# A change to a kernel

A Trainium2 kernel in raw Bass for eight cores. Each change is traced through the code before it is run; then its result is given, and at the end why.

## The inputs

From the reference program:

~~~python
kernel_name = 'mk_sandwich_d1_jaxref_1024_9f6f2f'
~~~

The reference program's inputs, by name, type and shape, before any split over the cores:

~~~text
L0_attn_x: float32 [8, 2048, 1024]
L0_attn_ln1_w: float32 [1024]
L0_attn_ln1_b: float32 [1024]
L0_attn_Wqk: float32 [256, 1024]
L0_attn_bqk: float32 [256]
L0_attn_Wv: float32 [2048, 1024]
L0_attn_bv: float32 [2048]
L0_attn_Wg: float32 [2048, 1024]
L0_attn_bg: float32 [2048]
L0_attn_Wo: float32 [1024, 2048]
L0_attn_bo: float32 [1024]
L0_attn_ln2_w: float32 [1024]
L0_attn_ln2_b: float32 [1024]
L0_attn_gamma: float32 [4, 256]
L0_attn_beta: float32 [4, 256]
L0_attn_pos_emb: float32 [65]
L0_ffn_W_fc: float32 [4096, 1024]
L0_ffn_b_fc: float32 [4096]
L0_ffn_A_fc: float32 [16, 1024]
L0_ffn_B_fc: float32 [4096, 16]
L0_ffn_W_proj: float32 [1024, 4096]
L0_ffn_b_proj: float32 [1024]
L0_ffn_A_proj: float32 [16, 4096]
L0_ffn_B_proj: float32 [1024, 16]
~~~

## The kernel

This version passes the check below. Parts that the changes do not touch are left out, as marked.

~~~python
import math
import numpy as np
import concourse.bass as bass
import concourse.mybir as mybir
from concourse.bass_utils import run_bass_kernel_spmd
F32 = mybir.dt.float32
BF16 = mybir.dt.bfloat16
AX = mybir.AxisListType.X
AF = mybir.ActivationFunctionType
OP = mybir.AluOpType
NCORES = 8
T = 2048
D = 1024
DQK = 256
E = 2048
FF = 4096
G = 64
NT = T // 128
ND = D // 128
NF = FF // 128
EPS = 1e-5
PI = math.pi
INV2PI = 1.0 / (2.0 * PI)
PI_LO = float(np.nextafter(np.float32(np.pi), np.float32(0.0)))
LORA_SCALING = 2.0
MAGIC = float(1.5 * 2 ** 23)
PORD = list(range(16, 20)) + list(range(24, 32)) + list(range(16)) + \
    list(range(20, 24))
HEAD_ORDER = (3, 0, 2, 1)
def proj_after(o1):
    return o1 >= 4 and o1 % 3 != 0
NP1 = sum(proj_after(o) for o in range(NF))
GATE_ORDER = [(g, k, e)
              for g, k in ((0, 0), (0, 1), (1, 0), (0, 2), (1, 1), (0, 3),
                           (1, 2), (1, 3), (2, 0), (2, 1), (2, 2), (2, 3),
                           (3, 0), (3, 1), (3, 2), (3, 3))
              for e in range(4)]
GATE_AT = {it: n for n, it in enumerate(GATE_ORDER)}
GATE_FILL = ((32, 34, 46), (46, 48, 59), (59, 61, 62), (62, 64, 64))
def gates_beside(k):
    if k == 0:
        return []
    return [(0, k - 1, e) for e in range(4)] + \
        ([(1, k - 2, e) for e in range(4)] if k > 1 else [])
def y_count(k, c):
    return c // 2 + 1 if k == 0 else 8 * k - 4 + c + 1
LN_STEPS = NT + 4
def ln_slots(i):
    return (0 if i < NT else 1 if i < NT + 2 else 2), (
        3 if i >= 4 else 2 if i >= 2 else 1)
class Count:
    def __init__(self):
        self.n = 0
    def up(self):
        self.n += 1
        return 1
def build_nc():
    nc = bass.Bass("TRN2", target_bir_lowering=False)
    dr = lambda name, shape, dt, kind: nc.dram_tensor(name, shape, dt, kind=kind).ap()
# ... lines 60 to 76 left out
    out_h = dr("out", [T, D], F32, "ExternalOutput")
    scr_q = nc.dram_tensor("scr_q", [2, 128], F32, kind="Internal").ap()
    x2_scr = nc.dram_tensor("scr_x2", [T, D], BF16, kind="Internal").ap()
    KB = 1024
    RU = 16512
    RW = RU + 64 * KB
    RY = RW + 64 * KB
    RX = RY + 32 * KB
    RS = RX + 16 * KB
    RC = RS + 16 * KB
    def at(name, cols, dt, offset):
        return nc.alloc_sbuf_tensor_at(name, [128, cols], dt, offset=offset)
    U = at("U", 32768, BF16, RU)
    H = at("H", 32768, BF16, RU)
    TAB = at("TAB", 32768, BF16, RU)
    ZX = at("ZX", 32768, BF16, RU)
    ANG = at("ANG", 16384, F32, RU)
    TABv = TAB[:, :].rearrange("p (k s c) -> p k s c", k=4, s=16)
    ANGv = ANG[:, :].rearrange("p (k s c) -> p k s c", k=4, s=8)
    TURN = ANGv[:, :, 2, :]
    RND = ANGv[:, :, 3, :]
    M1 = TABv[:, 0:2, 15, :]
    M2 = TABv[:, 2:4, 15, :]
    def u_at(k, ei):
        return U[:, (k * 16 + ei) * 512:(k * 16 + ei + 1) * 512]
    def zx_at(t):
        i = t % 8
        o = ((i // 2) * 16 + 11 + 2 * (i % 2)) * 512
        return ZX[:, o:o + 1024]
    V = at("V", 8192, BF16, RW)
    WA = at("WA", 4096, BF16, RW + 16 * KB)
    WC = at("WC", 4096, BF16, RW + 24 * KB)
    LKT = at("LKT", 4096, BF16, RW + 32 * KB)
    WB = at("WB", 4096, BF16, RW + 40 * KB)
    LQ = at("LQ", 4096, BF16, RW + 48 * KB)
    ATT = at("ATT", 2048, BF16, RW + 56 * KB)
    LINKV = at("LINKV", 1024, BF16, RW + 60 * KB)
    WQK = at("WQK", 2048, BF16, RW + 60 * KB)
    XB = [at("XB%d" % i, 1024, BF16, RW + o * KB)
          for i, o in enumerate((0, 2, 4, 58))]
    ZT = [at("ZT%d" % i, 1024, BF16, RW + o * KB)
          for i, o in enumerate((6, 8, 56))]
    OL = [at("OL%d" % i, 1024, BF16, RW + o * KB)
          for i, o in enumerate((10, 16))]
    Z2 = at("Z2", 2 * 1024, BF16, RW + 12 * KB)
    WF = WB
    WOL = at("WOL", 4096, BF16, RW + 32 * KB)
    WPJ = at("WPJ", 32 * 1024, BF16, RW)
    WPX = at("WPX", 4 * 1024, BF16, RX)
    WOX = at("WOX", 8 * 1024, BF16, RX)
    def wpj_at(f):
        if 20 <= f < 24:
            return WPX[:, (f - 20) * 1024:(f - 19) * 1024]
        return WPJ[:, f * 1024:(f + 1) * 1024]
    def wo_at(ei):
        if ei < 8:
            return WOX[:, ei * 1024:(ei + 1) * 1024]
        w = WC if ei < 12 else WOL
        return w[:, (ei % 4) * 1024:(ei % 4 + 1) * 1024]
    Y = at("Y", 16384, BF16, RY)
    OUT = at("OUT", 2 * 1024, F32, RY)
    X2T = at("X2T", 2 * 1024, BF16, RY + 8 * KB)
    def y_at(h, c, lo, n):
        o = (h * 8 + c) * 1024 + lo
        return Y[:, o:o + n]
    QK = at("QK", 2 * 1024, BF16, RX)
    UB = at("UB", 2 * 1024, BF16, RX + 4 * KB)
    LKF = at("LKF", 1024, BF16, RX + 8 * KB)
    QQ = at("QQ", 1024, BF16, RX + 10 * KB)
    QKK = at("QKK", 1024, BF16, RX + 12 * KB)
    SQ = at("SQ", 256, F32, RX + 14 * KB)
    BPJ = at("BPJ", 1024, BF16, RX + 8 * KB)
    APJ = at("APJ", 1024, BF16, RX + 10 * KB)
    BPJF = at("BPJF", 1024, F32, RX + 12 * KB)
    STG = at("STG", 4 * 1024, F32, RS)
    def stg_at(n):
        return STG[:, (n % 4) * 1024:(n % 4 + 1) * 1024]
    pos = [RC]
    def const(name, cols, dt):
        size = cols * (4 if dt == F32 else 2)
        t = at(name, cols, dt, pos[0])
        pos[0] += (size + 31) // 32 * 32
        return t
# ... lines 160 to 162 left out
    BRW = const("BRW", 1024, BF16)
    BV = at("BV", E, BF16, pos[0])
    BFCT = const("BFCT", 2048, BF16)
    AFC = const("AFC", 256, BF16)
    IDON = const("IDON", 256, BF16)
    IDENT = IDON[:, 0:128]
    ONES = IDON[:, 128:256]
    COLS = const("COLS", 146, F32)
    LN1W = COLS[:, 0:8]
    LN1B = COLS[:, 8:16]
    GAMT = COLS[:, 16:24]
    BETT = COLS[:, 24:32]
    BQK = COLS[:, 32:34]
    BGC = COLS[:, 34:50]
    BFCC = COLS[:, 50:82]
    BIAS64 = COLS[:, 82:146]
    PIDX = const("PIDX", 1, F32)
    FREQ = const("FREQ", 1, F32)
    HPI = const("HPI", 1, F32)
    EPSC = const("EPSC", 1, F32)
    E16 = const("E16", 1, F32)
    NE16 = const("NE16", 1, F32)
    PSC = const("PSC", 1, F32)
    ST6 = const("ST6", 4 * 12, F32)
    MV = const("MV", 2 * 8, F32)
    VR = const("VR", 2 * 4, F32)
    RV = const("RV", 2 * 4, F32)
    LA = const("LA", 2 * 4, F32)
    LB = const("LB", 2 * 4, F32)
    NM = const("NM", 2 * 4, F32)
    NHALF = const("NHALF", 4, F32)
    MXP = const("MXP", 64, F32)
    MXC = const("MXC", 2, F32)
    QS = const("QS", 8, F32)
    QS2 = const("QS2", 8, F32)
    FSC = at("FSC", 2 * 128, F32, RC + 4 * KB)
    T2P = at("T2P", 1024, BF16, RC)
    PP = [nc.alloc_psum_tensor("PP%d" % i, [128, 1024], F32) for i in range(4)]
    def ffn1_ps(h, o1):
        return PP[(o1 + 1) % 3 if h == 0 else o1 % 3]
    def bank(b):
        return PP[b // 2][:, (b % 2) * 512:(b % 2 + 1) * 512]
    sm = nc.alloc_semaphore
# ... lines 206 to 221 left out
    y2t_s = sm("z2_transposed")
    x2l_s = [sm("x2_tile0"), sm("x2_tile1")]
    ot_s = [sm("out_stored0"), sm("out_stored1")]
    idx_s = sm("iotas")
    turn_s = sm("turns")
    rs_s = sm("rsqrt_done")
    ms_s = sm("memsets")
    yTmm_s = sm("yT_mm")
    qkmm_s = sm("qk_mm")
    vmm_s = sm("v_mm")
    gmm_s = sm("gate_mm")
# ... lines 233 to 239 left out
    fmm_s = sm("ffn1_mm")
    t2mm_s = sm("lora2_mm")
    f2mm_s = sm("ffn2_mm")
    freq_s = sm("freqs")
    lns_s = sm("ln_sqrt")
    ab_s = sm("ln_bias")
    yev_s = sm("yT_out")
# ... lines 247 to 254 left out
    z2ev_s = sm("z2_out")
# ... lines 256 to 259 left out
    ofin_s = sm("ffn_ln_out")
    dv = sm("dve_step")
    ang_s = sm("angles")
    cosa_s = sm("cos_angles")
    xvar_s = sm("x_var")
    yd_s = sm("yT_out_vec")
    lnv_s = sm("ln_var")
    lnb_s = sm("ln_coefs")
    zdone_s = sm("z_tile")
    rope_s = sm("rope_done")
    lkev_s = sm("lkT_out")
# ... lines 271 to 278 left out
    out_s = sm("out_tile")
    with nc.Block() as block:
        @block.sync
        def _(sp):
            for n in range(NT):
                if n >= 4:
                    sp.wait_ge(zdone_s, n - 3)
                sp.dma_start(out=stg_at(n), in_=x_h[n * 128:(n + 1) * 128, :]
                             ).then_inc(stg_s[n % 4], 16)
            for i in range(64):
                if i < 4:
                    sp.wait_ge(zdone_s, 13 + i)
                else:
                    sp.wait_ge(mx_s, i - 3)
                src = wfc_h[i] if i < 32 else wpj_h[i - 32]
                sp.dma_start(out=stg_at(i), in_=src
                             ).then_inc(stg_s[i % 4], 16)
            def spread_max(r):
                sp.wait_ge(mxs_s, r + 1)
                sp.dma_start(out=scr_q[r:r + 1, :].rearrange("o p -> p o"),
                             in_=MXC[:, r:r + 1]).then_inc(qsc_s[r], 16)
                sp.wait_ge(qsc_s[r], 16)
                sp.dma_start(out=FSC[:, r * 128:(r + 1) * 128],
                             in_=scr_q[r:r + 1, :].broadcast_to([128, 128])
                             ).then_inc(qsc_s[r], 16)
            spread_max(0)
            sp.wait_ge(wo3_s, 16)
            for o1 in range(4):
                sp.wait_ge(mx_s, 61 + o1)
                sp.dma_start(out=stg_at(o1), in_=wfc_h[o1]
                             ).then_inc(stg_s[o1 % 4], 16)
            spread_max(1)
            order = [("f", o1) for o1 in range(4)]
            for o1 in range(4, NF):
                order.append(("f", o1))
                if proj_after(o1):
                    order.append(("p", sum(proj_after(o) for o in range(o1))))
            order += [("p", i) for i in range(NP1, NF)]
            order += [("f", NF + o1) for o1 in range(NF)]
            def transpose_z2(u):
                sp.wait_ge(z2ev_s, u + 1)
                if u:
                    sp.wait_ge(y2t_s, 16 * u)
                o = (u // 8) * 8192
                y3 = Y[:, o:o + 8192].rearrange("p (c k) -> p c k", c=8)
                sp.dma_start_transpose(
                    out=y3[:, :, (u % 8) * 128:(u % 8 + 1) * 128],
                    in_=Z2[:, (u % 2) * 1024:(u % 2 + 1) * 1024]
                ).then_inc(y2t_s, 16)
            for n in range(4, len(order)):
                if n == 8:
                    for u in range(13):
                        transpose_z2(u)
                if order[n - 1] in (("f", 7), ("f", 11), ("f", 15)):
                    transpose_z2(13 + order[n - 1][1] // 4 - 1)
                kind, i = order[n - 4]
                sp.wait_ge(q1_s if kind == "f" else q2_s, i + 1)
                kind, i = order[n]
                src = wfc_h[i % NF] if kind == "f" else wpj_h[PORD[i]]
                sp.dma_start(out=stg_at(n), in_=src
                             ).then_inc(stg_s[n % 4], 16)
        @block.gpsimd
        def _(g):
            def rstd(n, lo, hi):
                g.wait_ge(xvar_s, n + 1)
                g.tensor_tensor(out=RV[:, lo:hi], in0=VR[:, lo:hi],
                                in1=NHALF[:, 0:hi - lo], op=OP.pow
                                ).then_inc(rs_s, 1)
            def x_again(t):
                g.dma_start(out=XB[t % 4][:, :],
                            in_=x_h[t * 128:(t + 1) * 128, :]
                            ).then_inc(xb_s[t % 4], 16)
            g.iota(PIDX[:, :], [[1, 1]], channel_multiplier=1,
                   allow_small_or_imprecise_dtypes=True).then_inc(idx_s, 1)
            g.iota(RND, [[512, 4], [1, 512]], channel_multiplier=0,
                   allow_small_or_imprecise_dtypes=True).then_inc(idx_s, 1)
            g.memset(HPI[:, :], PI_LO / 2).then_inc(ms_s, 1)
            g.memset(EPSC[:, :], EPS).then_inc(ms_s, 1)
            g.memset(NHALF[:, :], -0.5).then_inc(ms_s, 1)
            for r in range(4):
                g.dma_start(out=BV[32 * r:32 * r + 1, :], in_=bv_h
# ... lines 360 to 407 left out
            g.dma_start(out=BFCT[:, :], in_=bfct_h).then_inc(bf_s, 16)
            for u in range(NT):
                xb = XB[u % 4][:, :]
                g.wait_ge(olnev_s, u + 1)
                g.wait_ge(xb_s[u % 4], 16 * (u // 4 + 1))
                g.tensor_tensor(out=xb, in0=xb, in1=OL[u % 2][:, :], op=OP.add
                                ).then_inc(x2_s, 1)
# ... lines 415 to 418 left out
                if 4 <= t < NT:
                    g.wait_ge(z2ev_s, t - 3)
                    g.wait_ge(st_s[t % 4], 16 * (t // 4))
                    x_again(t)
            g.wait_ge(womm_s, NT)
            g.dma_start(out=APJ[:, :], in_=apj_h).then_inc(late_s, 16)
            g.dma_start(out=BPJF[:, :], in_=bpj_h).then_inc(late_s, 16)
            for i in range(4):
                g.wait_ge(st_s[i], 16 * (NT // 4))
            g.wait_ge(fmm_s, NF)
            for t in range(NT + 2):
                if t >= 2:
                    u = t - 2
                    g.wait_ge(out_s, u + 1)
                    g.dma_start(out=out_h[u * 128:(u + 1) * 128, :],
                                in_=OUT[:, (u % 2) * 1024:(u % 2 + 1) * 1024]
                                ).then_inc(ot_s[u % 2], 16)
                if t < NT:
                    g.dma_start(out=X2T[:, (t % 2) * 1024:(t % 2 + 1) * 1024],
                                in_=x2_scr[t * 128:(t + 1) * 128, :]
                                ).then_inc(x2l_s[t % 2], 16)
            g.wait_ge(ot_s[0], 16 * 8)
            g.wait_ge(ot_s[1], 16 * 8)
        @block.tensor
        def _(pe):
            def lk_transpose(r):
                pe.wait_ge(rope_s, 4 * r + 1)
                for c2 in range(2):
                    if r < 3:
                        pe.wait_ge(yev_s, y_count(r + 1, 6 + c2))
                    elif c2 == 0:
                        pe.wait_ge(att_s, r)
                    else:
                        pe.wait_ge(lkev_s, 2 * r)
                    for tt in range(4):
                        m = pe.matmul(bank(6 + c2)[:, tt * 128:(tt + 1) * 128],
                                      LKF[:, c2 * 512 + tt * 128:
                                          c2 * 512 + (tt + 1) * 128],
                                      IDENT, start=True, stop=True)
                    m.then_inc(lktmm_s, 1)
            def scores(r):
                pe.wait_ge(rope_s, 4 * r + 3)
                pe.wait_ge(lkev_s, 2 * r + 1)
                for p in range(4):
                    for c2 in range(2):
                        m = pe.matmul(bank(6)[:, p * 128:(p + 1) * 128],
                                      QKK[:, c2 * 512 + p * 128:
                                          c2 * 512 + (p + 1) * 128],
                                      QQ[:, c2 * 512 + p * 128:
                                         c2 * 512 + (p + 1) * 128],
                                      start=c2 == 0, stop=c2 == 1)
                m.then_inc(scmm_s, 1)
# ... lines 471 to 508 left out
            def gate_chunk(gr, k):
                for e in range(4):
                    gate_item(gr, k, e)
            def linkv(gr):
                pe.wait_ge(vev_s, 16 * (gr + 1))
                if gr == 0:
                    pe.wait_ge(lkev_s, 8)
                for m2 in range(2):
                    for t in range(NT):
                        m = pe.matmul(bank(m2),
                                      LKT[:, t * DQK + m2 * 128:
                                          t * DQK + (m2 + 1) * 128],
                                      V[:, t * 512:(t + 1) * 512],
                                      start=t == 0, stop=t == NT - 1)
                    m.then_inc(lkvmm_s, 1)
# ... lines 524 to 571 left out
            def y_transpose0():
                for tt in range(4):
                    pe.wait_ge(zdone_s, tt + 1)
                    for c in range(ND):
                        m = pe.matmul(bank(c)[:, tt * 128:(tt + 1) * 128],
                                      zx_at(tt)[:, c * 128:(c + 1) * 128],
                                      IDENT, start=True, stop=True)
                        if tt == 3:
                            m.then_inc(yTmm_s, 1)
# ... lines 581 to 674 left out
            def lora1(h):
                for nh in range(2):
                    for c in range(ND):
                        for j in range(4):
                            m = pe.matmul(
                                PP[3][32 * j:32 * j + 32,
                                      nh * 512:(nh + 1) * 512],
                                AFC[:, c * 32:(c + 1) * 32],
                                y_at(h, c, nh * 512, 512),
                                start=c == 0, stop=c == ND - 1)
                m.then_inc(t1mm_s, 1)
# ... lines 686 to 719 left out
            def lora2(h):
# ... lines 721 to 732 left out
                m.then_inc(t2mm_s, 1)
            def ffn2_step(ps, i, f, first):
                for nh in range(2):
                    pe.matmul(ps[:, nh * 512:(nh + 1) * 512],
                              H[:, f * 1024 + i * 128:
                                f * 1024 + (i + 1) * 128],
                              wpj_at(f)[:, nh * 512:(nh + 1) * 512],
                              start=first, stop=False)
            def ffn2_end(ps, i):
                for nh in range(2):
                    m = pe.matmul(ps[:, nh * 512:(nh + 1) * 512],
                                  T2P[:, i * 128:(i + 1) * 128],
                                  BPJ[:, nh * 512:(nh + 1) * 512],
                                  start=False, stop=True)
                m.then_inc(f2mm_s, 1)
            pe.wait_ge(gt_s, 64)
            for t in range(5, NT):
# ... lines 750 to 767 left out
            for i in range(3, 8):
# ... lines 769 to 776 left out
                if i == 4:
                    pe.wait_ge(ofin_s, 4)
                    pe.wait_ge(y2t_s, 16 * NT)
                    lora1(1)
            for o1 in range(NF):
                ffn1(1, o1)
            pe.wait_ge(ofin_s, 8)
            lora2(1)
            for i in range(8):
                ps = PP[(i + 2) % 3]
                if i < 3:
                    pe.wait_ge(hev_s, 62 + i)
                else:
                    pe.wait_ge(ofin_s, 8 + i - 2)
                for f in range(NF):
                    ffn2_step(ps, i, f, f == 0)
                if i == 0:
                    pe.wait_ge(t2ev_s, 2)
                ffn2_end(ps, i)
        @block.scalar
        def _(a):
# ... lines 798 to 822 left out
            def v_out(gr, k):
                for tt in range(4):
                    n = 16 * gr + 4 * k + tt
                    a.wait_ge(vmm_s, n + 1)
                    t = 4 * k + tt
                    a.activation(out=V[:, t * 512:(t + 1) * 512],
                                 in_=bank(tt), func=AF.Silu
                                 ).then_inc(vev_s, 1)
            def gate_out(gr, k, e):
                n = GATE_AT[gr, k, e]
                a.wait_ge(gmm_s, n + 1)
                ei = 4 * gr + e
                a.activation(out=u_at(k, ei), in_=bank(4 + n % 2),
                             func=AF.Silu, bias=BGC[:, ei:ei + 1]
                             ).then_inc(gev_s, 1)
            def y_out(k, c):
                a.wait_ge(yTmm_s, 8 * k + c + 1)
                b = c if k == 0 else 4 + c % 4 if k == 1 else 6 + c % 2
                a.activation(out=y_at(k // 2, c, (k % 2) * 512, 512),
                             in_=bank(b), func=ident,
                             bias=LN1B[:, c:c + 1], scale=LN1W[:, c:c + 1]
                             ).then_inc(yev_s, 1)
            def qk_out(k):
                for qc in range(2):
                    a.wait_ge(qkmm_s, 2 * k + qc + 1)
                    q = (k % 2) * 1024 + qc * 512
                    a.activation(out=QK[:, q:q + 512], in_=bank(4 + qc),
                                 func=AF.Silu, bias=BQK[:, qc:qc + 1]
                                 ).then_inc(qkev_s, 1)
# ... lines 852 to 899 left out
            def ln_step(i):
                o = (i % 2) * 4
                lo, hi = ln_slots(i)
                a.wait_ge(lnv_s, i + 1)
                a.activation(out=LA[:, o + lo:o + hi], in_=RV[:, o + lo:o + hi],
                             func=AF.Sqrt).then_inc(lns_s, 1)
                a.wait_ge(lns_s, i + 1)
                for j in range(lo, hi):
                    a.activation(out=LB[:, o + j:o + j + 1],
                                 in_=NM[:, o + j:o + j + 1], func=ident,
                                 scale=LA[:, o + j:o + j + 1]
                                 ).then_inc(ab_s, k_ab.up())
                a.wait_ge(ab_s, k_ab.n)
                if 2 <= i <= NT + 1:
                    u = i - 2
                    if u >= 2:
                        a.wait_ge(x2_s, u - 1)
                    a.activation(out=OL[u % 2][:, :], in_=ZT[u % 3][:, :],
                                 func=ident, bias=LB[:, o + 1:o + 2],
                                 scale=LA[:, o + 1:o + 2]).then_inc(olnev_s, 1)
                if i < NT:
                    if i == 1:
                        a.wait_ge(pamm_s, 60)
                    a.activation(out=ZT[i % 3][:, :],
                                 in_=PP[i % 3][:, :], func=ident,
                                 bias=LB[:, o:o + 1], scale=LA[:, o:o + 1]
                                 ).then_inc(zev_s, 1)
                if i >= 4:
                    u = i - 4
                    if u >= 2:
                        a.wait_ge(y2t_s, 16 * (u - 1))
                    a.activation(out=Z2[:, (u % 2) * 1024:(u % 2 + 1) * 1024],
                                 in_=XB[u % 4][:, :],
                                 func=ident, bias=LB[:, o + 2:o + 3],
                                 scale=LA[:, o + 2:o + 3]).then_inc(z2ev_s, 1)
            def h_out(h, o1):
                n = h * NF + o1
                a.wait_ge(fmm_s, n + 1)
                ps = ffn1_ps(h, o1)
                a.activation(out=H[:, o1 * 1024:(o1 + 1) * 1024],
                             in_=ps[:, :], func=AF.Gelu,
                             bias=BFCC[:, o1:o1 + 1], scale=QS[:, 3:4]
                             ).then_inc(hev_s, 1)
            def lora1_out(h):
                a.wait_ge(t1mm_s, h + 1)
                a.activation(out=T1[:, :], in_=PP[3][:, :], func=ident,
                             scale=QS[:, 5:6]).then_inc(t1ev_s, 1)
            def lora2_out(h):
                a.wait_ge(t2mm_s, h + 1)
                a.activation(out=T2P[:, :], in_=PP[3][:, :], func=ident,
                             bias=E16[:, :], scale=QS2[:, 5:6]
                             ).then_inc(t2ev_s, 1)
            def final_out(t, ps):
                o = (t % 2) * 4
                a.wait_ge(lnv_s, LN_STEPS + t + 1)
                a.activation(out=LA[:, o + 3:o + 4], in_=RV[:, o:o + 1],
                             func=AF.Sqrt).then_inc(lns_s, 1)
                a.wait_ge(lnb_s, t + 1)
                if t >= 2:
                    a.wait_ge(ot_s[t % 2], 16 * (t // 2))
                a.activation(out=OUT[:, (t % 2) * 1024:(t % 2 + 1) * 1024],
                             in_=ps[:, :], func=ident, bias=LB[:, o:o + 1],
                             scale=LA[:, o:o + 1]).then_inc(ofin_s, 1)
            for i in range(NT):
                ln_step(i)
            a.wait_ge(qs_s, 1)
            lora1_out(0)
            ln_step(16)
            for o1 in range(NF):
                h_out(0, o1)
                if o1 in (1, 5, 9):
                    ln_step(17 + o1 // 4)
            a.wait_ge(qs_s, 3)
            a.wait_ge(late_s, 32)
            a.activation(out=BPJ[:, :], in_=BPJF[:, :], func=ident,
                         scale=PSC[:, :]).then_inc(bpj_s, 1)
            lora2_out(0)
            for t in range(8):
# ... lines 978 to 986 left out
        def _(v):
# ... lines 988 to 990 left out
            def stats(lo, hi, st, mv):
                v.bn_stats(out=ST6[:, st * 12:st * 12 + 6], in_=lo
                           ).then_inc(dv, k_dv.up())
                v.bn_stats(out=ST6[:, st * 12 + 6:st * 12 + 12], in_=hi
                           ).then_inc(dv, k_dv.up())
                v.wait_ge(dv, k_dv.n)
                v.bn_aggr(out=mv, in_=ST6[:, st * 12:st * 12 + 12]
                          ).then_inc(dv, k_dv.up())
            def stage_wait():
                n = staged[0]
                staged[0] += 1
                v.wait_ge(stg_s[n % 4], 16 * (n // 4 + 1))
                return stg_at(n)
            def x_stats(k, t0, t1, n, lo=0):
                par = k % 2
                mv3 = MV[:, par * 8:par * 8 + 8].rearrange(
                    "p (t s) -> p t s", s=2)
                for tt in range(t0, t1):
                    x = stage_wait()
                    stats(x[:, 0:512], x[:, 512:1024], tt, mv3[:, tt, :])
                if n is not None:
                    o = par * 4
                    v.wait_ge(dv, k_dv.n)
                    v.tensor_scalar(out=VR[:, o + lo:o + t1],
                                    in0=mv3[:, lo:t1, 1],
                                    scalar1=1.0 + EPS, scalar2=EPS * EPS,
                                    op0=OP.mult, op1=OP.add
                                    ).then_inc(xvar_s, 1)
# ... lines 1019 to 1031 left out
            def y_out0(c):
                v.wait_ge(yTmm_s, c + 1)
                v.tensor_scalar(out=y_at(0, c, 0, 512), in0=bank(c),
                                scalar1=LN1W[:, c:c + 1],
                                scalar2=LN1B[:, c:c + 1],
                                op0=OP.mult, op1=OP.add).then_inc(yd_s, 1)
            def angles():
                v.wait_ge(idx_s, 2)
                v.wait_ge(freq_s, 1)
                v.tensor_scalar(out=TURN, in0=RND, scalar1=FREQ[:, 0:1],
                                scalar2=INV2PI, op0=OP.mult, op1=OP.mult
                                ).then_inc(ang_s, 1)
                v.wait_ge(ang_s, 1)
                v.tensor_scalar(out=RND, in0=TURN, scalar1=MAGIC,
                                scalar2=MAGIC, op0=OP.add, op1=OP.subtract
                                ).then_inc(ang_s, 1)
            def cos_angles():
                v.wait_ge(turn_s, 1)
                v.scalar_tensor_tensor(out=RND, in0=TURN, scalar=0.25,
                                       in1=TURN, op0=OP.is_ge,
                                       op1=OP.subtract).then_inc(cosa_s, 1)
# ... lines 1053 to 1086 left out
            def lk_out(r):
                for c2 in range(2):
                    v.wait_ge(lktmm_s, 2 * r + c2 + 1)
                    v.tensor_copy(
                        out=LKT3[:, 4 * r:4 * r + 4, c2 * 128:(c2 + 1) * 128],
                        in_=bank(6 + c2).rearrange("p (t k) -> p t k", t=4)
                    ).then_inc(lkev_s, 1)
# ... lines 1094 to 1128 left out
            def gated(gr, k, e0):
                for e in (e0, e0 + 1):
                    n = 16 * gr + 4 * k + e
                    u = u_at(k, 4 * gr + e)
                    v.wait_ge(pamm_s, n + 1)
                    v.wait_ge(gev_s, GATE_AT[gr, k, e] + 1)
                    v.tensor_tensor(out=u, in0=bank(6 + n % 2), in1=u,
                                    op=OP.mult).then_inc(gt_s, 1)
# ... lines 1137 to 1159 left out
            def quantise(qsl, dst, done_s):
                w = stage_wait()
                v.tensor_scalar(out=w, in0=w, scalar1=qsl[:, 2:3],
                                scalar2=MAGIC, op0=OP.mult, op1=OP.add
                                ).then_inc(dv, k_dv.up())
                v.wait_ge(dv, k_dv.n)
                v.tensor_single_scalar(out=dst, in_=w, scalar=MAGIC,
                                       op=OP.subtract).then_inc(done_s, 1)
            def quant_fc(n):
                if n >= 4:
                    v.wait_ge(fmain_s, n - 3)
                quantise(QS, WF[:, (n % 4) * 1024:(n % 4 + 1) * 1024], q1_s)
            def quant_pj(i):
                if i == 0:
                    v.wait_ge(womm_s, NT)
                if i == 8:
                    v.wait_ge(olnev_s, NT)
                if i == 9:
                    v.wait_ge(z2ev_s, NT)
                    v.wait_ge(st_s[3], 16 * (NT // 4))
                if i == 12:
                    v.wait_ge(womm_s, NT)
                    v.wait_ge(y2t_s, 16 * NT)
                    for b in range(3):
                        v.wait_ge(st_s[b], 16 * (NT // 4))
                quantise(QS2, wpj_at(PORD[i]), q2_s)
            def ln_small(o, lo, hi, mv3):
                v.wait_ge(dv, k_dv.n)
                v.tensor_scalar(out=VR[:, o + lo:o + hi],
                                in0=mv3[:, lo:hi, 1], scalar1=1.0, scalar2=EPS,
                                op0=OP.mult, op1=OP.add
                                ).then_inc(dv, k_dv.up())
                v.tensor_single_scalar(out=NM[:, o + lo:o + hi],
                                       in_=mv3[:, lo:hi, 0], scalar=-1.0,
                                       op=OP.mult).then_inc(dv, k_dv.up())
                v.wait_ge(dv, k_dv.n)
                v.reciprocal(out=RV[:, o + lo:o + hi], in_=VR[:, o + lo:o + hi]
                             ).then_inc(lnv_s, 1)
            def ln_step(i):
                par = i % 2
                mv3 = MV[:, par * 8:par * 8 + 8].rearrange(
                    "p (t s) -> p t s", s=2)
                nx3 = MV[:, 8 - par * 8:16 - par * 8].rearrange(
                    "p (t s) -> p t s", s=2)
                if i < NT:
                    v.wait_ge(womm_s, i + 1)
                    ps = PP[i % 3]
                    stats(ps[:, 0:512], ps[:, 512:1024], 0, mv3[:, 0, :])
                ln_small(par * 4, *ln_slots(i), mv3)
                if 1 <= i <= NT:
                    u = i - 1
                    z = ZT[u % 3]
                    v.wait_ge(zev_s, u + 1)
                    v.tensor_mul(out=z[:, :], in0=z[:, :], in1=LN2W[:, :]
                                 ).then_inc(dv, k_dv.up())
                    v.wait_ge(dv, k_dv.n)
                    v.tensor_add(out=z[:, :], in0=z[:, :], in1=LN2B[:, :]
                                 ).then_inc(dv, k_dv.up())
                    v.wait_ge(dv, k_dv.n)
                    stats(z[:, 0:512], z[:, 512:1024], 1, nx3[:, 1, :])
                if 3 <= i <= NT + 2:
                    u = i - 3
                    xb = XB[u % 4]
                    v.wait_ge(x2_s, u + 1)
                    stats(xb[:, 0:512], xb[:, 512:1024], 2, nx3[:, 2, :])
            def final(t, ps):
                o = (t % 2) * 4
                mv = MV[:, (t % 2) * 8:(t % 2) * 8 + 2]
                v.wait_ge(f2mm_s, t + 1)
                stats(ps[:, 0:512], ps[:, 512:1024], 0, mv)
                v.wait_ge(dv, k_dv.n)
                v.scalar_tensor_tensor(
                    out=VR[:, o:o + 1], in0=mv[:, 1:2], scalar=QS2[:, 4:5],
                    in1=EPSC[:, :], op0=OP.mult, op1=OP.add
                ).then_inc(dv, k_dv.up())
                v.wait_ge(dv, k_dv.n)
                v.reciprocal(out=RV[:, o:o + 1], in_=VR[:, o:o + 1]
                             ).then_inc(lnv_s, 1)
                v.wait_ge(lns_s, LN_STEPS + t + 1)
                v.tensor_tensor(out=LA[:, o:o + 1], in0=LA[:, o + 3:o + 4],
                                in1=QS2[:, 3:4], op=OP.mult
                                ).then_inc(dv, k_dv.up())
                v.wait_ge(dv, k_dv.n)
                v.scalar_tensor_tensor(
                    out=LB[:, o:o + 1], in0=mv[:, 0:1], scalar=-1.0,
                    in1=LA[:, o:o + 1], op0=OP.mult, op1=OP.mult
                ).then_inc(lnb_s, 1)
            def final_add(t):
                ou = OUT[:, (t % 2) * 1024:(t % 2 + 1) * 1024]
                v.wait_ge(ofin_s, t + 1)
                v.wait_ge(x2l_s[t % 2], 16 * (t // 2 + 1))
                v.tensor_add(out=ou, in0=ou,
                             in1=X2T[:, (t % 2) * 1024:(t % 2 + 1) * 1024]
                             ).then_inc(out_s, 1)
            angles()
            x_stats(0, 0, 2, 0)
            x_stats(0, 2, 3, None)
# ... lines 1257 to 1263 left out
            v.tensor_single_scalar(out=E16[:, :], in_=PIDX[:, :], scalar=16.0,
                                   op=OP.is_equal).then_inc(dv, k_dv.up())
            v.wait_ge(dv, k_dv.n)
            v.tensor_scalar(out=NE16[:, :], in0=E16[:, :], scalar1=-1.0,
                            scalar2=1.0, op0=OP.mult, op1=OP.add
                            ).then_inc(dv, k_dv.up())
            v.wait_ge(ms_s, 4)
            x_stats(1, 0, 2, None)
# ... lines 1272 to 1321 left out
                out=PSC[:, :], in0=E16[:, :], scalar=QS2[:, 2:3],
                in1=NE16[:, :], op0=OP.mult, op1=OP.add
            ).then_inc(qs_s, 1)
            for i in range(8, NT + 1):
                ln_step(i)
            n_pj = 0
            for o1 in range(4, NF):
                quant_fc(o1)
                if o1 in (5, 9, 13):
                    ln_step(17 + o1 // 4 - 1)
                if proj_after(o1):
                    quant_pj(n_pj)
                    n_pj += 1
# ... lines 1335 to 1353 left out
    def by_group(w):
        wt = np.asarray(w).T.reshape(8, 128, 4, 512)
        return ct(wt.transpose(2, 1, 0, 3).reshape(4, 128, 4096))
# ... lines 1357 to 1404 left out
def kernel(**inputs):
    in_maps = _prep_inputs(inputs)
    nc = build_nc()
    res = run_bass_kernel_spmd(nc, in_maps, core_ids=list(range(NCORES)))
    out = np.stack([np.asarray(r["out"]) for r in res.results], axis=0)
    return out.astype(np.float32)
~~~

## The check

Each version is built for the chip and then run in the instruction-level simulator with its race detector on. The run must end, and the outputs must be finite and agree with the reference within bounds. A version can fail by a data race, a semaphore race, a deadlock, NaN or inf, wrong values, a read of memory that it has not written, or a refusal by the build. The simulator fills memory that was never written with NaN and refuses most reads of bytes that still belong to an earlier tile.

## Change 1, to the kernel above

~~~diff
--- before.py
+++ after.py
@@ -24,12 +24,13 @@
 PI_LO = float(np.nextafter(np.float32(np.pi), np.float32(0.0)))
 LORA_SCALING = 2.0
 MAGIC = float(1.5 * 2 ** 23)
-PORD = list(range(16, 20)) + list(range(24, 32)) + list(range(16)) + \
-    list(range(20, 24))
+PORD = list(range(24, 28)) + list(range(16, 20)) + list(range(28, 32)) + \
+    list(range(16)) + list(range(20, 24))
 HEAD_ORDER = (3, 0, 2, 1)
 def proj_after(o1):
-    return o1 >= 4 and o1 % 3 != 0
-NP1 = sum(proj_after(o) for o in range(NF))
+    return o1 >= 8 and o1 % 3 != 0
+NP0 = 4
+NP1 = NP0 + sum(proj_after(o) for o in range(NF))
 GATE_ORDER = [(g, k, e)
               for g, k in ((0, 0), (0, 1), (1, 0), (0, 2), (1, 1), (0, 3),
                            (1, 2), (1, 3), (2, 0), (2, 1), (2, 2), (2, 3),
@@ -45,6 +46,7 @@
 def y_count(k, c):
     return c // 2 + 1 if k == 0 else 8 * k - 4 + c + 1
 LN_STEPS = NT + 4
+LN_ACT = NT + 1
 def ln_slots(i):
     return (0 if i < NT else 1 if i < NT + 2 else 2), (
         3 if i >= 4 else 2 if i >= 2 else 1)
@@ -222,10 +224,12 @@
     y2t_s = sm("z2_transposed")
     x2l_s = [sm("x2_tile0"), sm("x2_tile1")]
     ot_s = [sm("out_stored0"), sm("out_stored1")]
+    otl_s = [sm("out_half0"), sm("out_half1")]
     idx_s = sm("iotas")
     turn_s = sm("turns")
     rs_s = sm("rsqrt_done")
     ms_s = sm("memsets")
+    lnp_s = sm("ln_coefs_pool")
     yTmm_s = sm("yT_mm")
     qkmm_s = sm("qk_mm")
     vmm_s = sm("v_mm")
@@ -240,6 +244,7 @@
     fmm_s = sm("ffn1_mm")
     t2mm_s = sm("lora2_mm")
     f2mm_s = sm("ffn2_mm")
+    f2h_s = sm("ffn2_half")
     freq_s = sm("freqs")
     lns_s = sm("ln_sqrt")
     ab_s = sm("ln_bias")
@@ -264,7 +269,6 @@
     xvar_s = sm("x_var")
     yd_s = sm("yT_out_vec")
     lnv_s = sm("ln_var")
-    lnb_s = sm("ln_coefs")
     zdone_s = sm("z_tile")
     rope_s = sm("rope_done")
     lkev_s = sm("lkT_out")
@@ -309,10 +313,12 @@
                              ).then_inc(stg_s[o1 % 4], 16)
             spread_max(1)
             order = [("f", o1) for o1 in range(4)]
+            order += [("p", i) for i in range(NP0)]
             for o1 in range(4, NF):
                 order.append(("f", o1))
                 if proj_after(o1):
-                    order.append(("p", sum(proj_after(o) for o in range(o1))))
+                    order.append(("p", NP0 + sum(proj_after(o)
+                                                 for o in range(o1))))
             order += [("p", i) for i in range(NP1, NF)]
             order += [("f", NF + o1) for o1 in range(NF)]
             def transpose_z2(u):
@@ -325,18 +331,26 @@
                     out=y3[:, :, (u % 8) * 128:(u % 8 + 1) * 128],
                     in_=Z2[:, (u % 2) * 1024:(u % 2 + 1) * 1024]
                 ).then_inc(y2t_s, 16)
+            ahead = {("f", 4): range(0, 7), ("f", 5): range(7, 9),
+                     ("f", 6): range(9, 11), ("f", 7): range(11, 13),
+                     ("f", 9): (13,), ("f", 11): (14,), ("f", 13): (15,)}
             for n in range(4, len(order)):
-                if n == 8:
-                    for u in range(13):
-                        transpose_z2(u)
-                if order[n - 1] in (("f", 7), ("f", 11), ("f", 15)):
-                    transpose_z2(13 + order[n - 1][1] // 4 - 1)
+                for u in ahead.get(order[n], ()):
+                    transpose_z2(u)
                 kind, i = order[n - 4]
                 sp.wait_ge(q1_s if kind == "f" else q2_s, i + 1)
                 kind, i = order[n]
                 src = wfc_h[i % NF] if kind == "f" else wpj_h[PORD[i]]
                 sp.dma_start(out=stg_at(n), in_=src
                              ).then_inc(stg_s[n % 4], 16)
+            for nh in range(2):
+                cols = slice(nh * 512, (nh + 1) * 512)
+                sp.wait_ge(out_s, NT + nh)
+                sp.dma_start(out=out_h[T - 128:T, cols],
+                             in_=OUT[:, 1024 + nh * 512:1536 + nh * 512]
+                             ).then_inc(otl_s[nh], 16)
+            sp.wait_ge(otl_s[0], 16)
+            sp.wait_ge(otl_s[1], 16)
         @block.gpsimd
         def _(g):
             def rstd(n, lo, hi):
@@ -344,6 +358,18 @@
                 g.tensor_tensor(out=RV[:, lo:hi], in0=VR[:, lo:hi],
                                 in1=NHALF[:, 0:hi - lo], op=OP.pow
                                 ).then_inc(rs_s, 1)
+            def ln_coefs(i):
+                lo, hi = ln_slots(i)
+                a, b = (i % 2) * 4 + lo, (i % 2) * 4 + hi
+                g.wait_ge(lnv_s, i + 1)
+                g.wait_ge(z2ev_s, i - 5)
+                g.tensor_tensor(out=LA[:, a:b], in0=VR[:, a:b],
+                                in1=NHALF[:, 0:hi - lo], op=OP.pow
+                                ).then_inc(lnp_s, 1)
+                g.wait_ge(lnp_s, 2 * (i - LN_ACT) + 1)
+                g.tensor_tensor(out=LB[:, a:b], in0=NM[:, a:b],
+                                in1=LA[:, a:b], op=OP.mult
+                                ).then_inc(lnp_s, 1)
             def x_again(t):
                 g.dma_start(out=XB[t % 4][:, :],
                             in_=x_h[t * 128:(t + 1) * 128, :]
@@ -408,6 +434,8 @@
             g.dma_start(out=BFCT[:, :], in_=bfct_h).then_inc(bf_s, 16)
             for u in range(NT):
                 xb = XB[u % 4][:, :]
+                if u == NT - 1:
+                    ln_coefs(LN_ACT)
                 g.wait_ge(olnev_s, u + 1)
                 g.wait_ge(xb_s[u % 4], 16 * (u // 4 + 1))
                 g.tensor_tensor(out=xb, in0=xb, in1=OL[u % 2][:, :], op=OP.add
@@ -420,13 +448,15 @@
                     g.wait_ge(z2ev_s, t - 3)
                     g.wait_ge(st_s[t % 4], 16 * (t // 4))
                     x_again(t)
+            for i in range(LN_ACT + 1, LN_STEPS):
+                ln_coefs(i)
             g.wait_ge(womm_s, NT)
             g.dma_start(out=APJ[:, :], in_=apj_h).then_inc(late_s, 16)
             g.dma_start(out=BPJF[:, :], in_=bpj_h).then_inc(late_s, 16)
             for i in range(4):
                 g.wait_ge(st_s[i], 16 * (NT // 4))
             g.wait_ge(fmm_s, NF)
-            for t in range(NT + 2):
+            for t in range(NT + 1):
                 if t >= 2:
                     u = t - 2
                     g.wait_ge(out_s, u + 1)
@@ -438,7 +468,7 @@
                                 in_=x2_scr[t * 128:(t + 1) * 128, :]
                                 ).then_inc(x2l_s[t % 2], 16)
             g.wait_ge(ot_s[0], 16 * 8)
-            g.wait_ge(ot_s[1], 16 * 8)
+            g.wait_ge(ot_s[1], 16 * 7)
         @block.tensor
         def _(pe):
             def lk_transpose(r):
@@ -738,6 +768,18 @@
                                 f * 1024 + (i + 1) * 128],
                               wpj_at(f)[:, nh * 512:(nh + 1) * 512],
                               start=first, stop=False)
+            def ffn2_halves(ps, i):
+                for nh in range(2):
+                    cols = slice(nh * 512, (nh + 1) * 512)
+                    for f in range(NF):
+                        pe.matmul(ps[:, cols],
+                                  H[:, f * 1024 + i * 128:
+                                    f * 1024 + (i + 1) * 128],
+                                  wpj_at(f)[:, cols], start=f == 0,
+                                  stop=False)
+                    m = pe.matmul(ps[:, cols], T2P[:, i * 128:(i + 1) * 128],
+                                  BPJ[:, cols], start=False, stop=True)
+                    m.then_inc(f2mm_s if nh else f2h_s, 1)
             def ffn2_end(ps, i):
                 for nh in range(2):
                     m = pe.matmul(ps[:, nh * 512:(nh + 1) * 512],
@@ -788,6 +830,9 @@
                     pe.wait_ge(hev_s, 62 + i)
                 else:
                     pe.wait_ge(ofin_s, 8 + i - 2)
+                if i == 7:
+                    ffn2_halves(ps, i)
+                    break
                 for f in range(NF):
                     ffn2_step(ps, i, f, f == 0)
                 if i == 0:
@@ -900,16 +945,20 @@
             def ln_step(i):
                 o = (i % 2) * 4
                 lo, hi = ln_slots(i)
-                a.wait_ge(lnv_s, i + 1)
-                a.activation(out=LA[:, o + lo:o + hi], in_=RV[:, o + lo:o + hi],
-                             func=AF.Sqrt).then_inc(lns_s, 1)
-                a.wait_ge(lns_s, i + 1)
-                for j in range(lo, hi):
-                    a.activation(out=LB[:, o + j:o + j + 1],
-                                 in_=NM[:, o + j:o + j + 1], func=ident,
-                                 scale=LA[:, o + j:o + j + 1]
-                                 ).then_inc(ab_s, k_ab.up())
-                a.wait_ge(ab_s, k_ab.n)
+                if i < LN_ACT:
+                    a.wait_ge(lnv_s, i + 1)
+                    a.activation(out=LA[:, o + lo:o + hi],
+                                 in_=RV[:, o + lo:o + hi],
+                                 func=AF.Sqrt).then_inc(lns_s, 1)
+                    a.wait_ge(lns_s, i + 1)
+                    for j in range(lo, hi):
+                        a.activation(out=LB[:, o + j:o + j + 1],
+                                     in_=NM[:, o + j:o + j + 1], func=ident,
+                                     scale=LA[:, o + j:o + j + 1]
+                                     ).then_inc(ab_s, k_ab.up())
+                    a.wait_ge(ab_s, k_ab.n)
+                else:
+                    a.wait_ge(lnp_s, 2 * (i - LN_ACT) + 2)
                 if 2 <= i <= NT + 1:
                     u = i - 2
                     if u >= 2:
@@ -952,14 +1001,23 @@
             def final_out(t, ps):
                 o = (t % 2) * 4
                 a.wait_ge(lnv_s, LN_STEPS + t + 1)
-                a.activation(out=LA[:, o + 3:o + 4], in_=RV[:, o:o + 1],
-                             func=AF.Sqrt).then_inc(lns_s, 1)
-                a.wait_ge(lnb_s, t + 1)
+                a.activation(out=LA[:, o:o + 1], in_=RV[:, o:o + 1],
+                             func=AF.Sqrt, scale=QS2[:, 4:5]
+                             ).then_inc(lns_s, 1)
+                a.wait_ge(lns_s, LN_ACT + t + 1)
+                a.activation(out=LB[:, o:o + 1], in_=NM[:, o:o + 1],
+                             func=ident, scale=LA[:, o:o + 1]
+                             ).then_inc(ab_s, k_ab.up())
+                a.wait_ge(ab_s, k_ab.n)
                 if t >= 2:
                     a.wait_ge(ot_s[t % 2], 16 * (t // 2))
-                a.activation(out=OUT[:, (t % 2) * 1024:(t % 2 + 1) * 1024],
-                             in_=ps[:, :], func=ident, bias=LB[:, o:o + 1],
-                             scale=LA[:, o:o + 1]).then_inc(ofin_s, 1)
+                for lo, n in ((0, 1024),) if t < NT - 1 else \
+                        ((0, 512), (512, 512)):
+                    at_o = (t % 2) * 1024 + lo
+                    a.activation(out=OUT[:, at_o:at_o + n],
+                                 in_=ps[:, lo:lo + n], func=ident,
+                                 bias=LB[:, o:o + 1], scale=LA[:, o:o + 1]
+                                 ).then_inc(ofin_s, 1)
             for i in range(NT):
                 ln_step(i)
             a.wait_ge(qs_s, 1)
@@ -967,8 +1025,8 @@
             ln_step(16)
             for o1 in range(NF):
                 h_out(0, o1)
-                if o1 in (1, 5, 9):
-                    ln_step(17 + o1 // 4)
+                if o1 in (1, 3, 5):
+                    ln_step(LN_ACT + o1 // 2)
             a.wait_ge(qs_s, 3)
             a.wait_ge(late_s, 32)
             a.activation(out=BPJ[:, :], in_=BPJF[:, :], func=ident,
@@ -1170,7 +1228,7 @@
                     v.wait_ge(fmain_s, n - 3)
                 quantise(QS, WF[:, (n % 4) * 1024:(n % 4 + 1) * 1024], q1_s)
             def quant_pj(i):
-                if i == 0:
+                if i == 4:
                     v.wait_ge(womm_s, NT)
                 if i == 8:
                     v.wait_ge(olnev_s, NT)
@@ -1183,18 +1241,26 @@
                     for b in range(3):
                         v.wait_ge(st_s[b], 16 * (NT // 4))
                 quantise(QS2, wpj_at(PORD[i]), q2_s)
-            def ln_small(o, lo, hi, mv3):
+            def ln_small(i, mv3):
+                lo, hi = ln_slots(i)
+                o = (i % 2) * 4
                 v.wait_ge(dv, k_dv.n)
                 v.tensor_scalar(out=VR[:, o + lo:o + hi],
                                 in0=mv3[:, lo:hi, 1], scalar1=1.0, scalar2=EPS,
                                 op0=OP.mult, op1=OP.add
                                 ).then_inc(dv, k_dv.up())
-                v.tensor_single_scalar(out=NM[:, o + lo:o + hi],
-                                       in_=mv3[:, lo:hi, 0], scalar=-1.0,
-                                       op=OP.mult).then_inc(dv, k_dv.up())
-                v.wait_ge(dv, k_dv.n)
-                v.reciprocal(out=RV[:, o + lo:o + hi], in_=VR[:, o + lo:o + hi]
-                             ).then_inc(lnv_s, 1)
+                if i < LN_ACT:
+                    v.tensor_single_scalar(out=NM[:, o + lo:o + hi],
+                                           in_=mv3[:, lo:hi, 0], scalar=-1.0,
+                                           op=OP.mult).then_inc(dv, k_dv.up())
+                    v.wait_ge(dv, k_dv.n)
+                    v.reciprocal(out=RV[:, o + lo:o + hi],
+                                 in_=VR[:, o + lo:o + hi]).then_inc(lnv_s, 1)
+                else:
+                    v.wait_ge(dv, k_dv.n)
+                    v.tensor_single_scalar(out=NM[:, o + lo:o + hi],
+                                           in_=mv3[:, lo:hi, 0], scalar=-1.0,
+                                           op=OP.mult).then_inc(lnv_s, 1)
             def ln_step(i):
                 par = i % 2
                 mv3 = MV[:, par * 8:par * 8 + 8].rearrange(
@@ -1205,7 +1271,7 @@
                     v.wait_ge(womm_s, i + 1)
                     ps = PP[i % 3]
                     stats(ps[:, 0:512], ps[:, 512:1024], 0, mv3[:, 0, :])
-                ln_small(par * 4, *ln_slots(i), mv3)
+                ln_small(i, mv3)
                 if 1 <= i <= NT:
                     u = i - 1
                     z = ZT[u % 3]
@@ -1225,32 +1291,41 @@
             def final(t, ps):
                 o = (t % 2) * 4
                 mv = MV[:, (t % 2) * 8:(t % 2) * 8 + 2]
-                v.wait_ge(f2mm_s, t + 1)
-                stats(ps[:, 0:512], ps[:, 512:1024], 0, mv)
+                if t < NT - 1:
+                    v.wait_ge(f2mm_s, t + 1)
+                    stats(ps[:, 0:512], ps[:, 512:1024], 0, mv)
+                else:
+                    v.wait_ge(f2h_s, 1)
+                    v.bn_stats(out=ST6[:, 0:6], in_=ps[:, 0:512]
+                               ).then_inc(dv, k_dv.up())
+                    v.wait_ge(f2mm_s, NT)
+                    v.bn_stats(out=ST6[:, 6:12], in_=ps[:, 512:1024]
+                               ).then_inc(dv, k_dv.up())
+                    v.wait_ge(dv, k_dv.n)
+                    v.bn_aggr(out=mv, in_=ST6[:, 0:12]
+                              ).then_inc(dv, k_dv.up())
                 v.wait_ge(dv, k_dv.n)
                 v.scalar_tensor_tensor(
                     out=VR[:, o:o + 1], in0=mv[:, 1:2], scalar=QS2[:, 4:5],
                     in1=EPSC[:, :], op0=OP.mult, op1=OP.add
                 ).then_inc(dv, k_dv.up())
+                v.tensor_single_scalar(out=NM[:, o:o + 1], in_=mv[:, 0:1],
+                                       scalar=-1.0, op=OP.mult
+                                       ).then_inc(dv, k_dv.up())
                 v.wait_ge(dv, k_dv.n)
                 v.reciprocal(out=RV[:, o:o + 1], in_=VR[:, o:o + 1]
                              ).then_inc(lnv_s, 1)
-                v.wait_ge(lns_s, LN_STEPS + t + 1)
-                v.tensor_tensor(out=LA[:, o:o + 1], in0=LA[:, o + 3:o + 4],
-                                in1=QS2[:, 3:4], op=OP.mult
-                                ).then_inc(dv, k_dv.up())
-                v.wait_ge(dv, k_dv.n)
-                v.scalar_tensor_tensor(
-                    out=LB[:, o:o + 1], in0=mv[:, 0:1], scalar=-1.0,
-                    in1=LA[:, o:o + 1], op0=OP.mult, op1=OP.mult
-                ).then_inc(lnb_s, 1)
             def final_add(t):
-                ou = OUT[:, (t % 2) * 1024:(t % 2 + 1) * 1024]
-                v.wait_ge(ofin_s, t + 1)
                 v.wait_ge(x2l_s[t % 2], 16 * (t // 2 + 1))
-                v.tensor_add(out=ou, in0=ou,
-                             in1=X2T[:, (t % 2) * 1024:(t % 2 + 1) * 1024]
-                             ).then_inc(out_s, 1)
+                for j, (lo, n) in enumerate(
+                        ((0, 1024),) if t < NT - 1 else
+                        ((0, 512), (512, 512))):
+                    at_o = (t % 2) * 1024 + lo
+                    v.wait_ge(ofin_s, t + 1 + j)
+                    v.tensor_add(out=OUT[:, at_o:at_o + n],
+                                 in0=OUT[:, at_o:at_o + n],
+                                 in1=X2T[:, at_o:at_o + n]
+                                 ).then_inc(out_s, 1)
             angles()
             x_stats(0, 0, 2, 0)
             x_stats(0, 2, 3, None)
@@ -1322,13 +1397,15 @@
                 out=PSC[:, :], in0=E16[:, :], scalar=QS2[:, 2:3],
                 in1=NE16[:, :], op0=OP.mult, op1=OP.add
             ).then_inc(qs_s, 1)
-            for i in range(8, NT + 1):
+            for i in range(8, LN_ACT + 1):
                 ln_step(i)
-            n_pj = 0
+                if i in (9, 11, 13, 15):
+                    quant_pj((i - 9) // 2)
+            n_pj = NP0
             for o1 in range(4, NF):
                 quant_fc(o1)
-                if o1 in (5, 9, 13):
-                    ln_step(17 + o1 // 4 - 1)
+                if o1 in (6, 8):
+                    ln_step(LN_ACT + o1 // 2 - 2)
                 if proj_after(o1):
                     quant_pj(n_pj)
                     n_pj += 1
~~~

### Trace

1. Hunks in order, without judgement.
- `PORD`, `proj_after`, `NP0`, `NP1`: order and timing of the projection rows in `WPJ`.
- `LN_ACT = 17`; new semaphores `otl_s`, `lnp_s`, `f2h_s`; `lnb_s` goes.
- SP: `order` gains p0..p3 before f4; transposes are spread by `ahead`; SP stores the last output tile in halves.
- Pool: `ln_coefs` writes `LA`, `LB` for steps 17..19; its store loop is one trip shorter.
- PE: `ffn2_halves` for the last tile.
- ACT: `ln_step` splits at 17; `final_out` computes `LA`/`LB` itself, with the last tile in halves; late steps follow h_out 1, 3, 5.
- DVE: `ln_small`, `final`, `final_add`, `quant_pj` placement and its waits.

2. Projection bytes. Row f sits at RW + 2f KB, except f 20..23, which sit in `WPX`.
- p0..p3 are now f 24..27, RW+48..56 KB, which is `LQ`. `XB`, `ZT`, `OL`, `Z2` sit at 0..18, 56 and 58 KB, `WOL` at 32..40, `WF` at 40..48. None meets 48..56.
- Is `LQ` still read? p0 follows DVE `ln_step(9)`, which waits `womm_s` 10. PE issued tiles 5 and up only after `gt_s` 64, so after all gated attention. MATMULs complete in program order, so the earlier reads are finished.
- p4..p7 are f 16..19 (`WOL`), guarded by `if i == 4: v.wait_ge(womm_s, NT)`.
- p8 is f 28 (`ZT2`) and waits `olnev_s` 16. p9 is f 29 (`XB3`) and waits `z2ev_s` 16 and `st_s[3]`. p12 is f 0 and keeps its waits. The indices still fit.

3. Do staging and consumption agree? `NP1` = 4 + (24 − 8) = 20.
- SP order: f0..3 (n 0..3), p0..3 (4..7), f4..f7 (8..11), f8 12, p4 13, f9 14, f10 15, p5 16, f11 17, p6 18, f12 19, f13 20, p7 21.
- DVE: p0..p3 after steps 9, 11, 13, 15; then f4..f7, f8, p4, f9, f10, p5. This is the same sequence, and `n_pj` ends at 20. The remaining consumer is left out.
- `QS2` is used before `PSC` is formed, ahead of `ln_step(8)`, so the scale exists at p0. The body of `scales` is left out.

4. Can the spread transposes deadlock? ACT step i (tile i−4) waits for i−5 transposes.
- p0..p3 staging (n 4..7) waits only on q1 1..4, with no transpose in front.
- ACT 12 needs tiles 0..6: the prelude of n=8, no q2 wait before it.
- ACT 13 needs tile 7: the prelude of n=9, after q2 ≥ 1 (DVE past step 9).
- ACT 15 and 16 need tiles 9 and 10: n=10, after q2 ≥ 2 (DVE past step 11). DVE step 11 needs `zev_s` 11 and `x2_s` 9, both resting on ACT step 10.
- ACT 17 needs tile 11: n=11, after q2 ≥ 3 (DVE past step 13). ACT 18 needs tile 12, whose `z2ev_s` 13 comes from ACT 16.
- ACT 16 follows `lora1_out(0)`. Half 0 of `Y` holds tiles 0..7, already transposed by n=9. PE's exact wait is left out.
- ACT 19 needs tile 13: n=14, after n=13 waits `q1_s` 6. `quant_fc(5)` waits `fmain_s` 2 and nothing from ACT 19.
- Tiles 14 and 15 precede f11 and f13, after `z2ev_s` 15 and 16, available once DVE steps 18 (o1=6) and 19 (o1=8) ran. `quant_fc(8)` waits `fmain_s` 5; that PSUM, PP[2], is freed by h_out 1. The body of `ffn1` is left out. No cycle appears.

5. Pool coefficients.
- Step 17: `ln_coefs(17)` stands before `g.wait_ge(olnev_s, 16)`, which ACT 17 supplies after `lnp_s` 2. DVE increments `lnv_s` to 18 in `ln_small`, before its own `x2_s` 15 wait, and Pool has already supplied 15. The chain closes.
- Slots: 17 gives 1:3, 18 and 19 give 2:3, so `NHALF` width is at most 2. Waits on `lnp_s` are 1, 3, 5 inside and 2, 4, 6 on ACT.
- Overwriting `LA`/`LB`: the previous user of the parity is step i−2, whose last read is the Z2 activation, `z2ev_s` = i−5: 12, 13, 14. They match.
- Could DVE 19 overwrite `VR`/`NM` slot 2 while Pool reads it for 17? DVE 18 waits `x2_s` 16; Pool needed `olnev_s` 16 for it, and ACT needed `lnp_s` 2 for that. Ordered by semaphores throughout.
- DVE 17 overwriting `NM` after ACT 15: DVE 16 waited `zev_s` 16. DVE 18 after ACT 16: `x2_s` 15 rests on `olnev_s` 15.
- Values: `VR` includes eps, the power −0.5 gives rstd, and `LB = NM * LA`. GPSIMD touches only SBUF, and `rstd` already uses the same pow form.
- `lnv_s` now fires on the `NM` op, issued after `wait_ge(dv, ...)` has covered `VR`.

6. Counts in the final part.
- `lns_s`: 17 from ln steps, then 18+t; the wait is `LN_ACT + t + 1`. `lnv_s`: 20 steps, wait 21+t. ab waits use `k_ab`.
- `sqrt(QS2[4]·RV)` equals `QS2[3]·sqrt(RV)` if column 4 is the square of column 3. `VR = var*QS2[4] + EPS` uses column 4 as exactly that variance factor; its producer is left out.
- `LA[o:o+1]` and `LB` have ACT as only writer here; Pool wrote slots 1..2.

7. The removed `v.wait_ge(lns_s, ...)`. Does anything stop `final(t)` writing `RV`/`NM` while ACT reads those of t−2?
- In half 1, `f2mm_s` t+1 rests on `ofin_s` ≥ t−2, covering tiles through t−3 only. That is one tile short.
- `final_add(t-2)` waits `ofin_s` t−1, after the `RV` and `NM` reads of t−2. If DVE places adds at most one tile behind, the write is ordered. The calling loop is left out, so this is the riskiest access; an add two tiles late would be needed to expose it.

8. Last tile.
- PE half 0 completes one bank with `f2h_s`; the other half is another 2 KiB bank, so DVE's first `bn_stats` does not collide. `f2mm_s` reaches 16 with half 1.
- `ofin_s` reaches 16 and 17; `final_add` waits 16 and 17; `out_s` reaches 16 and 17; SP waits the same.
- Pool trips t=2..16 store tiles 0..14: `ot_s[0]` 8 and `ot_s[1]` 7. ACT at t=15 waits `ot_s[1]` 16·7. The column offsets 1024 and 1536 agree on ACT, DVE and SP.
- `X2T` tile 15 is loaded at Pool t=15 after `out_s` 14, which ends the read of tile 13.
- PE's largest `ofin_s` wait is 13, untouched by the split increments.

9. Build side: no SBUF tensor is added, the operands of the moved coefficient work are fp32 SBUF columns, and every printed use of `lnb_s` is gone.

10. Weighing. No printed line gives a failure. The riskiest new access is DVE's `RV`/`NM` write in `final`, closed by `v.wait_ge(ofin_s, t + 1 + j)` if the unseen loop runs adds no more than one tile behind. Next is the early write over `LQ`, closed by `v.wait_ge(womm_s, i + 1)` at i=9. The forecast is a pass, with a data race as the leading alternative.

Verdict before the run: it passes the check (chance of passing: 80 in 100).

### Result

The version passed the check. It also gave the right result on a Trainium2 chip.

## Why change 1 passed

A near version failed with a data race:

~~~text
RaceCondition: Single-core race (core 0)
WRITE(LA_104) without proper synchronization with prior op READ(LA_104) which is Activation instruction #320, but this WRITE is only synchronized with Activation instructions through #319.
Prior Instruction I-6690 : ACT Activation out=[dt.bfloat16@Z2_66_set+1024:[[2048, 128], [1, 1024]]] in=[dt.bfloat16@XB1_58_set:[[1024, 128], [1, 1024]], dt.float32@LB_105_set+6:[[8, 128], [1, 1]], dt.float32@LA_104_set+6:[[8, 128], [1, 1]], 0] func=ActivationFunctionType.Identity  update:S[z2_out]++1
[cut]
~~~

From that version to this one:

~~~diff
--- before.py
+++ after.py
@@ -363,4 +363,5 @@
                 a, b = (i % 2) * 4 + lo, (i % 2) * 4 + hi
                 g.wait_ge(lnv_s, i + 1)
+                g.wait_ge(z2ev_s, i - 5)
                 g.tensor_tensor(out=LA[:, a:b], in0=VR[:, a:b],
                                 in1=NHALF[:, 0:hi - lo], op=OP.pow
~~~

The closest risk is Pool writing the last coefficients while ACT still reads the previous ones of the same parity. `ln_coefs(19)` writes `LA` and `LB` at column 6. ACT step 17 reads that column for tile 13 in its Z2 activation. `g.wait_ge(z2ev_s, i - 5)` requires `z2ev_s` 14, and that activation makes the 14th increment.

The near version lacks this line. Its message shows an activation from `XB1` into `Z2` at +1024, with scale and bias at +6 of `LA` and `LB`. Those operands fit tile 13. Step 17 has no ZT activation, so its OL activation directly precedes the Z2 one, matching "only synchronized with Activation instructions through #319" against #320.

Without the line, Pool's knowledge of ACT ends at `olnev_s` 16, the OL activation. `lnv_s` 20 adds only DVE progress, which rests on `x2_s` 16 and so on that same increment. The writer is likely the `OP.pow` tensor_tensor of `ln_coefs(19)`; the message names only `LA`.

The rule comes from the message and the code: an overwrite on another engine must be ordered after the last read, as by a wait on a semaphore raised by the last reader or by a later compute instruction of its engine. An earlier activation's increment is not enough.

The trace in hindsight. The forecast was right. Step 5 decided it: the last read of the parity is the Z2 activation, and the thresholds `i - 5` recount to 12, 13 and 14. Of these, 14 is the one the near message points to. Step 10 ranked the `RV`/`NM` write in `final` as the riskiest, while the fault shown nearby was on `LA`, which step 5 had closed.

Steps 3, 4, 6 and 7 leaned on left-out lines: the remaining staging consumer, the `ffn1` and `lora1(0)` waits, the producer of `QS2` column 4, and the loop that places `final_add`. The clean race check settles the step 7 doubt for the checker. The run also ended with right values, which settles the other three there, and the chip result was right too.

To carry over. When coefficient work moves from the consuming engine to another one, find the last instruction that reads the old slot and check that the new writer's waits cover that instruction, as by its own increment or a later compute increment of its engine, at the right count. An increment from the instruction just before it leaves the overwrite open.
